# A change to a kernel

A Trainium2 kernel in raw Bass. Each change is traced through the code before it is run; then its result is given, and at the end why.

## The inputs

From the reference program:

~~~python
kernel_name = 'mk_decoder_preln_d2_seqx_r8_a07fb5'
~~~

The reference program's inputs, by name, type and shape:

~~~text
x: float32 [1, 1024, 128]
ctx_768: float32 [1, 6404, 96]
L0_attn_w_q: float32 [128, 128]
L0_attn_w_k: float32 [128, 128]
L0_attn_w_v: float32 [128, 128]
L0_attn_w_o: float32 [128, 128]
L0_xattn_wq: float32 [128, 128]
L0_xattn_bq: float32 [128]
L0_xattn_wk: float32 [96, 128]
L0_xattn_bk: float32 [128]
L0_xattn_wv: float32 [96, 128]
L0_xattn_bv: float32 [128]
L0_xattn_wo: float32 [128, 128]
L0_xattn_bo: float32 [128]
L0_ffn_rw1: float32 [128, 512]
L0_ffn_rb1: float32 [512]
L0_ffn_rw2: float32 [512, 8]
L0_ffn_rb2: float32 [8]
L0_ffn_W1: float32 [8, 128, 512]
L0_ffn_b1: float32 [8, 512]
L0_ffn_W2: float32 [8, 512, 128]
L0_ffn_b2: float32 [8, 128]
L1_attn_Wq: float32 [128, 128]
L1_attn_bq: float32 [128]
L1_attn_Wdown: float32 [128, 32]
L1_attn_bdown: float32 [32]
L1_attn_Wup: float32 [32, 256]
L1_attn_bup: float32 [256]
L1_attn_Wout: float32 [128, 128]
L1_attn_bout: float32 [128]
L1_xattn_w_q: float32 [128, 1024]
L1_xattn_w_kv: float32 [96, 2048]
L1_xattn_w_out: float32 [1024, 128]
L1_xattn_b_out: float32 [128]
L1_ffn_Wg: float32 [128, 8]
L1_ffn_bg: float32 [8]
L1_ffn_W1: float32 [8, 128, 512]
L1_ffn_W2: float32 [8, 512, 128]
L1_ffn_W3: float32 [8, 128, 512]
~~~

## The kernel

This version passes the check below. Parts that the changes do not touch are left out, as marked.

~~~python
from contextlib import ExitStack
import numpy as np
import concourse.bass as bass
from concourse import mybir
from concourse.alu_op_type import AluOpType as ALU
F32, BF16, F32R = mybir.dt.float32, mybir.dt.bfloat16, mybir.dt.float32r
ACT = mybir.ActivationFunctionType
AX = mybir.AxisListType.X
P = 128
T, D = 1024, 128
TT = T // P
HALF = 512
HALVES = T // HALF
HEADS, DH = 16, D // 16
NCTX, DC = 6404, 96
KT = -(-NCTX // P)
NPAD = KT * P
LAST_ROWS = NCTX - (KT - 1) * P
EPS = 1e-5
MASKED = -1e30
GROUP = 4
GROUPS = HEADS // GROUP
PARTS = 3
ONE_ROW = PARTS * 32
DH2 = 64
FF, FC, EXPERTS = 512, 4, 8
LATENT = 32
class Mem:
    def __init__(self, nc, stack, prefix):
        self.nc, self.stack, self.prefix, self.sems = nc, stack, prefix, []
        stack.callback(self.zero_semaphores)
    def zero_semaphores(self):
        if self.sems:
            self.nc.clear_and_free_semaphores(self.sems)
            self.nc.all_engine_barrier()
    def sb(self, name, shape, dtype=F32):
        return self.stack.enter_context(self.nc.sbuf_tensor(f"{self.prefix}_{name}", shape, dtype))
    def sem(self, name):
        self.sems.append(self.nc.alloc_semaphore(name=f"{self.prefix}_{name}"))
        return self.sems[-1]
def chained(engine, sem):
    count = [0]
    def step(instruction):
        count[0] += 1
        instruction.then_inc(sem, 1)
        engine.wait_ge(sem, count[0])
    return step
def flat(t):
    return t.rearrange("p a b -> p (a b)")
# ... lines 50 to 77 left out
        def _(pool):
            pool.memset(power[:, :], -0.5).then_inc(power_set, 1)
            pool.wait_ge(power_set, 1)
            pool.wait_ge(var_ready, 1)
            pool.tensor_tensor(rstd[:, :], var[:, :], power[:, :], ALU.pow).then_inc(rstd_ready, 1)
        @block.tensor
        def _(pe):
            pe.wait_ge(xn_ready, 1)
            for t in range(TT):
                i = pe.transpose(PS[:, t // 4, (t % 4) * P:(t % 4 + 1) * P], xn[:, t, :], ident[:, :])
                if t % 4 == 3:
                    i.then_inc(turned, 1)
        @block.scalar
        def _(act):
            act.wait_ge(turned, 2)
            act.activation(xnT[:, HALF:T], PS[:, 1, :], ACT.Copy).then_inc(copied, 1)
def project_small_heads(nc, name, m, PS, keysT, krows, nkeys, wk, wv, qsrcT, wq, bq, kparts, qparts, Vall):
# ... lines 95 to 97 left out
    with ExitStack() as stack:
# ... lines 99 to 127 left out
        def _(act):
            for n, (kind, c, w) in enumerate(fills):
                act.wait_ge(filled, n + 1)
                if n >= 2:
                    act.wait_ge(part3, n - 1)
                    act.wait_ge(out[n % 2], 16 * PARTS * (n // 2))
                act.activation(biased[:, n % 2, 0:w], PS[:, n % 2, 0:w], ACT.Identity,
                               bias=bq if kind == "q" and bq is not None else 0.0).then_inc(biased_ok, 1)
                act.wait_ge(biased_ok, n + 1)
                act.activation(parts[:, n % 2, 0, 0:w], biased[:, n % 2, 0:w], ACT.Copy).then_inc(part1, 1)
                act.wait_ge(rest1, n + 1)
                act.activation(parts[:, n % 2, 1, 0:w], rest[:, n % 2, 0:w], ACT.Copy).then_inc(part2, 1)
# ... lines 140 to 155 left out
        def _(pool):
            pool.memset(Vall[:, 0:ntiles, :, DH:DH + 1], 1.0).then_inc(ones_set, 1)
            if nkeys % P:
                pool.wait_ge(ones_set, 1)
                pool.memset(Vall[:, ntiles - 1, :, DH:DH + 1], 0.0).then_inc(ones_set, 1)
                pool.wait_ge(ones_set, 2)
                pool.memset(Vall[0:nkeys % P, ntiles - 1, :, DH:DH + 1], 1.0).then_inc(ones_set, 1)
        @block.sync
        def _(sp):
            for n, (kind, c, w) in enumerate(fills):
                sp.wait_ge(part3, n + 1)
                dst = qparts if kind == "q" else kparts
                for j in range(PARTS):
                    sp.dma_start(dst[j, :, c:c + w], parts[:, n % 2, j, 0:w]).then_inc(out[n % 2], 16)
            for b in range(2):
                sp.wait_ge(out[b], 16 * PARTS * ((len(fills) - b + 1) // 2))
def attend_small_heads(nc, name, PS, ident, identb, ones_col, nkeys, kparts, qparts, Vall, O, causal=None):
# ... lines 173 to 175 left out
    WIDE = 4 * HALF
    max_chunks = []
    for j in range(GROUP):
        for qt in range(TT):
# ... lines 180 to 183 left out
    NMAX, NEXP = len(max_chunks), GROUP * ntiles
    def halves(kt):
        return [hf for hf in range(HALVES) if not causal or kt * P < (hf + 1) * HALF]
    last_tile = [max(kt for kt in range(ntiles) if hf in halves(kt)) for hf in range(HALVES)]
    LOADS = 2 * PARTS * PARTS
    PSf = PS[:, :, :].rearrange("p a b -> p (a b)")
    with ExitStack() as stack:
# ... lines 191 to 206 left out
        ZEROS = 5
        @block.gpsimd
        def _(pool):
            pool.memset(Kst[:, :, :], 0.0).then_inc(zeroed, 1)
            pool.memset(Qst[:, :, :], 0.0).then_inc(zeroed, 1)
            pool.memset(Vst[:, :, :, :], 0.0).then_inc(zeroed, 1)
            pool.memset(prob[:, :, :], 0.0).then_inc(zeroed, 1)
            pool.wait_ge(zeroed, 4)
            pool.memset(Kst[ONE_ROW:ONE_ROW + 1, :, 0:nkeys], 1.0).then_inc(zeroed, 1)
            pool.wait_ge(zeroed, ZEROS)
            with pool.Fori(0, GROUPS) as g:
                pool.tensor_copy(Vst[:, :, :, 0:DH + 1],
                                 Vall[:, 0:ntiles, bass.ds(g * GROUP, GROUP), :]).then_inc(staged, 1)
                pool.wait_ge(pv_done, (g + 1) * ntiles)
# ... lines 221 to 223 left out
            def load(rows):
                for j in range(PARTS):
                    for i in range(PARTS):
                        r = 32 * j + 8 * i
                        for part, stack_, src in ((j, Kst, kparts), (i, Qst, qparts)):
                            w = npad if stack_ is Kst else T
                            sp.dma_start(stack_[r:r + DH, :, 0:w], src[part, rows, 0:w].rearrange(
                                "(h d) n -> d h n", d=DH)).then_inc(loaded, 16)
# ... lines 232 to 262 left out
                def weigh(kt):
                    pe.wait_ge(exped, g * NEXP + GROUP * (kt + 1))
                    for hf in halves(kt):
                        for j in range(GROUP):
                            i = pe.matmul(PS[32 * j:32 * j + 32, 6 + hf, :], Vst[:, kt, j, :],
                                          prob[:, (kt % 2) * GROUP + j, hf * HALF:(hf + 1) * HALF],
                                          start=(kt == 0), stop=(kt == last_tile[hf]), tile_position=(0, 32 * j))
                    i.then_inc(pv_done, 1)
# ... lines 271 to 337 left out
def attend_context_heads(nc, name, PS, ident, kparts, qparts, Vall, O):
    scale = 1.0 / float(np.sqrt(DH))
    WIDE = 4 * HALF
    CHUNK = 4
    NCH = -(-KT // CHUNK)
    NEXP = GROUP * KT
    first_items = [(j, qt, k0, min(WIDE, NCTX - k0), k0 // WIDE)
                   for j in range(GROUP) for qt in range(TT) for k0 in range(0, NCTX, WIDE)]
    FIRST_PIECES = -(-NCTX // WIDE)
    items = [(c, j, qt) for c in range(NCH) for j in range(GROUP) for qt in range(TT)]
    NMAX, NFIRST = len(items), len(first_items)
    BEHIND = 5
    PER_STEP = 8
    ORDER = ("max", 0, "max", "max", 1, "max", "half 0", "max", 2, "max", "half 1", "max", 3, "max")
# ... lines 352 to 358 left out
    def width(c):
        return min(CHUNK * P, NCTX - c * CHUNK * P)
    def loads_of(c, n):
        return n * ((NCH + 1 - c % 2) // 2) + (c // 2 + 1)
    PSf = PS[:, :, :].rearrange("p a b -> p (a b)")
    with ExitStack() as stack:
# ... lines 365 to 383 left out
        ZEROS = 5
        @block.gpsimd
        def _(pool):
            pool.memset(Kst[:, :, :], 0.0).then_inc(zeroed, 1)
            pool.memset(Qnext[:, :, :], 0.0).then_inc(zeroed, 1)
            pool.memset(Vst[:, :, :, :], 0.0).then_inc(zeroed, 1)
            pool.wait_ge(zeroed, 4)
            pool.memset(Kst[ONE_ROW:ONE_ROW + 1, :, 0:NCTX], 1.0).then_inc(zeroed, 1)
            pool.wait_ge(zeroed, ZEROS)
            with pool.Fori(0, GROUPS) as g:
                pool.tensor_copy(Vst[:, :, :, 0:DH + 1],
                                 Vall[:, 0:KT, bass.ds(g * GROUP, GROUP), :]).then_inc(staged, 1)
                pool.wait_ge(pv_done, (g + 1) * KT)
        @block.sync
        def _(sp):
            def load(stack_, src, rows, cols, done):
                for j in range(PARTS):
                    for i in range(PARTS):
                        r = 32 * j + 8 * i
                        part = j if stack_ is Kst else i
                        sp.dma_start(stack_[r:r + DH, :, cols], src[part, rows, cols].rearrange(
                            "(h d) n -> d h n", d=DH)).then_inc(done, 16)
            sp.wait_ge(zeroed, ZEROS)
            load(Qnext, qparts, bass.ds(0, GROUP * DH), slice(0, T), q_loaded)
# ... lines 408 to 417 left out
        def _(pe):
            LOADS = 16 * PARTS * PARTS
            def turn(n):
                pe.wait_ge(top_ready, n)
                for j in range(GROUP):
                    if j >= 2:
                        pe.wait_ge(top_negated, (n - 1) * GROUP + (j - 1))
                    for t in range(TT):
                        at = (j % 2) * T + t * P
                        i = pe.matmul(PSf[ONE_ROW:ONE_ROW + 1, at:at + P], top[:, j * TT + t:j * TT + t + 1],
                                      ident[:, :], start=True, stop=True, tile_position=(0, ONE_ROW))
                    i.then_inc(top_turned, 1)
            def group(g, last):
# ... lines 431 to 445 left out
                def score(kt, j):
                    n = kt * GROUP + j
                    if n >= 2:
                        pe.wait_ge(exped, g * NEXP + (n - 1))
                    for hf in range(HALVES):
                        i = pe.matmul(PS[:, 2 * (n % 2) + hf, :], Kst[:, j, kt * P:(kt + 1) * P],
                                      Qst[:, j, hf * HALF:(hf + 1) * HALF], start=True, stop=True)
                    i.then_inc(scored, 1)
                def weigh(kt, hf):
                    if hf == 0:
                        pe.wait_ge(exped, g * NEXP + GROUP * (kt + 1))
                    for j in range(GROUP):
                        i = pe.matmul(PS[32 * j:32 * j + 32, 4 + hf, :], Vst[:, kt, j, :],
                                      prob[:, (kt % 2) * GROUP + j, hf * HALF:(hf + 1) * HALF],
                                      start=(kt == 0), stop=(kt == KT - 1), tile_position=(0, 32 * j))
                    if hf == 1:
                        i.then_inc(pv_done, 1)
                pe.wait_ge(top_negated, (g + 1) * GROUP)
                pe.wait_ge(staged, g + 1)
                for kt in range(KT):
                    todo = [] if last else list(plan[kt])
                    for what in ORDER:
# ... lines 468 to 472 left out
                        elif kt >= 1:
                            weigh(kt - 1, int(what[-1]))
                todo = [] if last else list(left)
                for item in todo[:4]:
                    take_max(item)
# ... lines 478 to 492 left out
            pe.wait_ge(k_loaded, LOADS)
            for n, (j, qt, k0, w, _) in enumerate(first_items):
                if n >= 2:
                    pe.wait_ge(first_reduced, n - 1)
                for k in range(k0, k0 + w, HALF):
                    e = min(HALF, k0 + w - k)
                    at = (n % 2) * WIDE + k - k0
                    i = pe.matmul(PSf[:, at:at + e], Qnext[:, j, qt * P:(qt + 1) * P], Kst[:, j, k:k + e],
                                  start=True, stop=True)
                i.then_inc(first_scored, 1)
# ... lines 503 to 508 left out
            def move(n):
                act.wait_ge(q_loaded, n * (16 * PARTS * PARTS))
                for j in range(GROUP):
                    act.activation(Qst[:, j, :], Qnext[:, j, :], ACT.Copy).then_inc(q_moved, 1)
            def negate(n):
                act.wait_ge(q_moved, n * GROUP)
                for j in range(0, GROUP, 2):
                    act.wait_ge(top_turned, (n - 1) * GROUP + (j + 1))
                    if j >= 2:
                        act.wait_ge(top_negated, (n - 1) * GROUP + j)
                    act.activation(Qst[ONE_ROW:ONE_ROW + 1, j, :], PSf[ONE_ROW:ONE_ROW + 1, 0:T],
                                   ACT.Copy, scale=-1.0).then_inc(top_negated, 1)
# ... lines 521 to 541 left out
        def _(dve):
            def negate(n):
                dve.wait_ge(q_moved, n * GROUP)
                for j in range(1, GROUP, 2):
                    dve.wait_ge(top_turned, (n - 1) * GROUP + (j + 1))
                    dve.wait_ge(top_negated, (n - 1) * GROUP + j)
                    dve.tensor_scalar(Qst[ONE_ROW:ONE_ROW + 1, j, :], PSf[ONE_ROW:ONE_ROW + 1, T:2 * T],
                                      -1.0, None, ALU.mult).then_inc(top_negated, 1)
            def finish(g):
                dve.wait_ge(out_turned, g + 1)
                turned = PSf[:, 6 * HALF:8 * HALF].rearrange("p (t j c) -> p t j c", t=TT, j=GROUP)
                dve.reciprocal(inv[:, :, :], turned[:, :, :, DH:DH + 1].rearrange("p t j c -> p t (j c)")
                               ).then_inc(inverted, 1)
                dve.wait_ge(inverted, g + 1)
                rows = slice(g * 32, g * 32 + 32) if isinstance(g, int) else bass.ds(g * 32, 32)
                dve.tensor_tensor(O[:, :, rows].rearrange("p t (j d) -> p t j d", d=DH),
                                  turned[:, :, :, 0:DH], inv[:, :, :].unsqueeze(3).to_broadcast([P, TT, GROUP, DH]),
                                  ALU.mult).then_inc(normed, 1)
            dve.memset(Qst[:, :, :], 0.0).then_inc(zeroed, 1)
            for n, (j, qt, k0, w, piece) in enumerate(first_items):
                dve.wait_ge(first_scored, n + 1)
                at = (n % 2) * WIDE
                dve.tensor_reduce(top_piece[:, j * TT + qt, piece:piece + 1], PSf[:, at:at + w], AX,
                                  ALU.max).then_inc(first_reduced, 1)
            dve.wait_ge(first_reduced, NFIRST)
# ... lines 567 to 569 left out
            with dve.Fori(0, GROUPS - 1) as g:
                for n, (c, j, qt) in enumerate(items):
                    dve.wait_ge(max_scored, g * NMAX + (n + 1))
                    dve.tensor_reduce(top_piece[:, j * TT + qt, c:c + 1], PS[:, 6 + n % 2, 0:width(c)], AX,
                                      ALU.max).then_inc(max_reduced, 1)
                dve.wait_ge(max_reduced, (g + 1) * NMAX)
# ... lines 576 to 579 left out
def project_out(nc, name, PS, O, x, w, bias_row, ones_row, ident):
    with ExitStack() as stack:
        m = Mem(nc, stack, name)
        OT = m.sb("OT", [P, T])
# ... lines 584 to 586 left out
        def _(pe):
            for t in range(TT):
                i = pe.transpose(PS[:, t // 4, (t % 4) * P:(t % 4 + 1) * P], O[:, t, :], ident[:, :])
                if t % 4 == 3:
                    i.then_inc(turned, 1)
            pe.wait_ge(copied, 2)
            for t in range(TT):
                at = PS[:, 2 + t // 4, (t % 4) * P:(t % 4 + 1) * P]
                i = pe.matmul(at, OT[:, t * P:(t + 1) * P], w, start=True, stop=bias_row is None)
                if bias_row is not None:
                    i = pe.matmul(at, ones_row, bias_row, start=False, stop=True)
            i.then_inc(summed, 1)
        @block.scalar
        def _(act):
            for b in range(2):
                act.wait_ge(turned, b + 1)
                act.activation(OT[:, b * HALF:(b + 1) * HALF], PS[:, b, :], ACT.Copy).then_inc(copied, 1)
        @block.vector
        def _(dve):
            dve.wait_ge(summed, 1)
            dve.tensor_tensor(flat(x[:, :, :]), flat(x[:, :, :]), flat(PS[:, 2:4, :]), ALU.add).then_inc(added, 1)
def attend_over_heads(nc, name, PS, xnT, O, A, ones_row):
    HQ = DH // 2
    with ExitStack() as stack:
# ... lines 611 to 630 left out
        def _(sp):
            for dst, src in ((wq[:, :], A["mla_wq"]), (wdown[:, :], A["mla_wdown"]), (wup[:, :], A["mla_wup"]),
                             (bq[:, :], A["mla_bq"]), (bdown[:, :], A["mla_bdown"]), (trig[:, :, :, :], A["trig"])):
                sp.dma_start(dst, src).then_inc(loaded, 16)
        @block.tensor
        def _(pe):
            pe.wait_ge(loaded, 96)
            for hf in range(HALVES):
                i = pe.matmul(PS[0:LATENT, hf, :], wdown[:, :], xnT[:, hf * HALF:(hf + 1) * HALF],
                              start=True, stop=True)
# ... lines 641 to 653 left out
        def _(act):
# ... lines 655 to 665 left out
            act.activation(a, a, ACT.Exp, scale=1.0 / float(np.sqrt(DH))).then_inc(exped, 1)
        def rope(engine, step, dst, src, a, b, done):
            cos = trig[:, 0, :, :].unsqueeze(2).to_broadcast([P, TT, HEADS, HQ])
            sin = trig[:, 1, :, :].unsqueeze(2).to_broadcast([P, TT, HEADS, HQ])
            x1, x2 = src[:, :, :, 0:HQ], src[:, :, :, HQ:DH]
            step(engine.tensor_tensor(a, x1, cos, ALU.mult))
            step(engine.tensor_tensor(b, x2, sin, ALU.mult))
            step(engine.tensor_tensor(dst[:, :, :, 0:HQ], a, b, ALU.subtract))
            step(engine.tensor_tensor(a, x1, sin, ALU.mult))
            step(engine.tensor_tensor(b, x2, cos, ALU.mult))
            engine.tensor_tensor(dst[:, :, :, HQ:DH], a, b, ALU.add).then_inc(done, 1)
        @block.gpsimd
        def _(pool):
# ... lines 679 to 684 left out
            for n in range(2 * TT):
# ... lines 686 to 688 left out
                if n < TT:
                    pool.tensor_tensor(prod[:, n % 2, :].rearrange("p (h g d) -> p h g d", h=HEADS, g=HEADS),
                                       q[:, t, :, :].unsqueeze(2).to_broadcast([P, HEADS, HEADS, DH]),
                                       k[:, t, :, :].unsqueeze(1).to_broadcast([P, HEADS, HEADS, DH]),
                                       ALU.mult).then_inc(multiplied, 1)
                else:
                    if n == TT:
                        pool.wait_ge(divided, 1)
# ... lines 697 to 705 left out
            raw = raw_q[:, :, :].rearrange("p t (h d) -> p t h d", h=HEADS)
            rope(dve, step, q, raw, t1[:, :, :, :], t2[:, :, :, :], q_ready)
            for t in range(TT):
                dve.wait_ge(multiplied, t + 1)
                dve.tensor_reduce(att[:, t, :, :].rearrange("p h g -> p (h g)"),
                                  prod[:, t % 2, :].rearrange("p (a d) -> p a d", d=DH), AX,
                                  ALU.add).then_inc(reduced, 1)
            dve.wait_ge(reduced, TT)
            rows = att[:, :, :, :].rearrange("p t h g -> p (t h) g")
            topr = top[:, :, :].rearrange("p t h -> p (t h)")
            totr = total[:, :, :].rearrange("p t h -> p (t h)")
            step(dve.tensor_reduce(topr, rows, AX, ALU.max))
            dve.tensor_tensor(rows, rows, topr.unsqueeze(2).to_broadcast([P, TT * HEADS, HEADS]),
                              ALU.subtract).then_inc(shifted, 1)
            dve.wait_ge(exped, 1)
            step(dve.tensor_reduce(totr, rows, AX, ALU.add))
            step(dve.reciprocal(totr, totr))
            dve.tensor_tensor(rows, rows, totr.unsqueeze(2).to_broadcast([P, TT * HEADS, HEADS]),
                              ALU.mult).then_inc(divided, 1)
            for n in range(TT, 2 * TT):
                dve.wait_ge(multiplied, n + 1)
                dve.tensor_reduce(O[:, n - TT, :], prod[:, n % 2, :].rearrange("p (a g) -> p a g", g=HEADS), AX,
                                  ALU.add).then_inc(reduced, 1)
def attend_wide_heads(nc, name, PS, ident, ctxT, xnT, x, O, A, ones_row):
    scale = DH2 ** -0.5
    KF = -(-NPAD // HALF)
    VF = -(-KT // 4)
    MF = -(-NCTX // HALF)
    PAIRS = HEADS // 2
    finish = [("y", k) for k in range(TT // 2)]
    prepare = ([("q", hf) for hf in range(HALVES)] + [("k", f) for f in range(KF)]
               + [("m", qt, f) for qt in range(TT) for f in range(MF)])
    first = prepare + [("next v", 0)]
    def plan_of(last):
        spread = finish + ([] if last else prepare)
        plan = []
        for kt in range(KT):
            items = [("v", f) for f in range(1, VF) if kt == max(1, 4 * f - 3)]
            if kt == 4 * VF - 3 and not last:
                items.append(("next v", 0))
            end = -(-len(spread) * (kt + 1) // STEPS)
            plan.append(items + spread[min(len(spread), -(-len(spread) * kt // STEPS)):min(len(spread), end)])
        return plan
    STEPS = KT - 1
    plans = {last: plan_of(last) for last in (False, True)}
    orders = {last: [item for items in plans[last] for item in items] for last in (False, True)}
    copies_of = {"q": 2, "k": 1, "v": 1, "next v": 1, "m": 0, "y": 0}
    def copies_to(order, i):
        return sum(copies_of[item[0]] for item in order[:i])
    NFIRST, NSIDE = len(first), len(orders[False])
    CFIRST, COPIES = copies_to(first, NFIRST), copies_to(orders[False], NSIDE)
    PSf = PS[:, :, :].rearrange("p a b -> p (a b)")
    SIDE = 6
    with ExitStack() as stack:
        m = Mem(nc, stack, name)
        kA, kB = m.sb("kA", [P, 2, NPAD], F32R), m.sb("kB", [P, 2, NPAD], F32R)
        qA, qB = m.sb("qA", [P, 2, T], F32R), m.sb("qB", [P, 2, T], F32R)
        vals = m.sb("vals", [P, 2, 4, 2 * DH2], F32R)
        wk, wq, wv = m.sb("wk", [DC, 2, P]), m.sb("wq", [P, 2, P]), m.sb("wv", [DC, 2, P])
        wo, bo, ones_col = m.sb("wo", [P, 2, D]), m.sb("bo", [1, D]), m.sb("ones_col", [P, 1])
        prob, prob_sum = m.sb("prob", [P, 2, T]), m.sb("prob_sum", [P, 2, T])
        prob_hi, prob_lo = m.sb("prob_hi", [P, 2, T], F32R), m.sb("prob_lo", [P, 2, T], F32R)
        top_piece, top = m.sb("top_piece", [P, TT, MF]), m.sb("top", [P, TT])
        head_out = flat(O[:, :, :])
        inv, scaled = m.sb("inv", [P, 2, 1]), m.sb("scaled", [P, 2, D])
# ... lines 771 to 773 left out
        high_ready, low_ready, summed = m.sem("high_ready"), m.sem("low_ready"), m.sem("summed")
        side_filled, side_copied, side_freed = m.sem("side_filled"), m.sem("side_copied"), m.sem("side_freed")
        top_ready, top_turned, top_negated = m.sem("top_ready"), m.sem("top_turned"), m.sem("top_negated")
        scored, exped, pv_done, out_copied = m.sem("scored"), m.sem("exped"), m.sem("pv_done"), m.sem("out_copied")
        inverted, multiplied, added = m.sem("inverted"), m.sem("multiplied"), m.sem("added")
        bias_summed, bias_added = m.sem("bias_summed"), m.sem("bias_added")
        block = stack.enter_context(nc.Block())
        def side_base(h):
            return h * NSIDE + NFIRST
        def copies_base(h):
            return h * COPIES + CFIRST
        def buffer(u, kt):
            return (u * KT + kt) % 2
        def value_slot(item, u):
            return ((u + (item[0] == "next v")) * VF + item[1]) % 2
        @block.gpsimd
        def _(pool):
# ... lines 791 to 795 left out
                pool.wait_ge(zeroed, n + 1)
            pool.memset(inv[:, :, :], 1.0).then_inc(out_copied, 1)
            pool.memset(prob_sum[:, 1, :], 1.0).then_inc(summed, 2)
            with pool.Fori(0, PAIRS) as p:
                for u in range(2):
                    h = p * 2 + u
                    for kt in range(KT):
                        rows = P if kt < KT - 1 else LAST_ROWS
                        now = prob[0:rows, buffer(u, kt), :]
                        total = prob_sum[0:rows, u, :]
                        pool.wait_ge(exped, h * KT + (kt + 1))
                        pool.wait_ge(summed, h * KT + (kt + 2))
                        if kt == 0:
                            pool.tensor_tensor(total, now, ones_col[0:rows, :].to_broadcast([rows, T]), ALU.mult).then_inc(summed, 1)
                        else:
                            pool.tensor_tensor(total, total, now, ALU.add).then_inc(summed, 1)
        @block.sync
        def _(sp):
            def load_head(head, u):
                sp.dma_start(wk[:, u, :].unsqueeze(1), A["x1_wk"][:, head, :]).then_inc(w_loaded[u], 16)
                sp.dma_start(wq[:, u, :].unsqueeze(1), A["x1_wq"][:, head, :]).then_inc(w_loaded[u], 16)
            def load_out(head, u):
                sp.dma_start(wo[:, u, :].unsqueeze(1), A["x1_wo"][:, head, :]).then_inc(wo_loaded[u], 16)
            def load_values(cols, u):
                sp.dma_start(wv[:, u, :], A["x1_wv"][:, cols]).then_inc(wv_loaded[u], 16)
            sp.dma_start(bo[:, :], A["x1_bo"]).then_inc(bo_loaded, 16)
            for u in range(2):
                load_head(bass.ds(u, 1), u)
                load_out(bass.ds(u, 1), u)
                load_values(bass.ds(u * DH2, P), u)
            sp.wait_ge(side_filled, HALVES + KF)
            load_head(bass.ds(2, 1), 0)
            used = orders[False].index(("k", KF - 1)) + 1
            values_used = orders[False].index(("v", VF - 1)) + 1
            with sp.Fori(0, PAIRS - 1) as p:
                for u in range(2):
                    sp.wait_ge(side_filled, side_base(p * 2 + u) + used)
                    load_head(bass.ds(2 * p + (u + 3), 1), 1 - u)
                    load_out(bass.ds(2 * p + (u + 2), 1), u)
                    sp.wait_ge(side_filled, side_base(p * 2 + u) + values_used)
                    load_values(bass.ds((2 * p + (u + 2)) * DH2, P), u)
            sp.wait_ge(side_filled, side_base(HEADS - 2) + (orders[False].index(finish[-1]) + 1))
            load_out(bass.ds(HEADS, 1), 0)
            sp.wait_ge(w_loaded[0], 32 * (PAIRS + 1))
        @block.tensor
        def _(pe):
            def side(item, i, base, v):
                bank = SIDE + i % 2
                if i >= 2:
                    pe.wait_ge(side_freed, base + (i - 1))
                if item[0] == "y":
                    for j in range(2):
                        t = 2 * item[1] + j
                        at = j * (D + 1)
                        pe.matmul(PS[:, bank, at:at + D], head_out[:, t * P:(t + 1) * P], wo[:, 1 - v, :],
                                  start=True, stop=True)
                        ins = pe.matmul(PS[:, bank, at + D:at + D + 1], prob_sum[:, v, t * P:(t + 1) * P],
                                        ones_col[:, :], start=True, stop=True)
                elif item[0] == "q":
                    ins = pe.matmul(PS[:, bank, :], wq[:, v, :], xnT[:, item[1] * HALF:(item[1] + 1) * HALF],
                                    start=True, stop=True)
                elif item[0] == "k":
                    c = item[1] * HALF
                    w = min(HALF, NPAD - c)
                    ins = pe.matmul(PS[:, bank, 0:w], wk[:, v, :], ctxT[0:DC, c:c + w], start=True, stop=True)
                elif "v" in item[0]:
                    w = wv[:, v if item[0] == "next v" else 1 - v, :]
                    for t in range(4 * item[1], min(KT, 4 * item[1] + 4)):
                        ins = pe.matmul(PS[:, bank, t % 4 * P:(t % 4 + 1) * P], ctxT[0:DC, t * P:(t + 1) * P], w,
                                        start=True, stop=True)
                else:
                    qt, c = item[1], item[2] * HALF
                    w = min(HALF, NCTX - c)
                    ins = pe.matmul(PS[:, bank, 0:w], qA[:, v, qt * P:(qt + 1) * P], kA[:, v, c:c + w],
                                    start=True, stop=True)
                ins.then_inc(side_filled, 1)
            def turn(n):
                pe.wait_ge(top_ready, n)
                for t in range(TT):
                    i = pe.matmul(PSf[DH2:DH2 + 1, SIDE * HALF + t * P:SIDE * HALF + (t + 1) * P], top[:, t:t + 1],
                                  ident[:, :], start=True, stop=True, tile_position=(0, DH2))
                i.then_inc(top_turned, 1)
            def head(p, u, h, last):
                v = 1 - u
                plan, order = plans[last], orders[last]
                done = [0]
                pe.wait_ge(top_negated, h + 1)
                pe.wait_ge(wo_loaded[u], (p + 1) * 16)
                pe.wait_ge(wv_loaded[u], (p + 1) * 16)
                if not last:
                    pe.wait_ge(w_loaded[v], (p + 1 + u) * 32)
                    pe.wait_ge(wv_loaded[v], (p + 1 + u) * 16)
                def take(item):
                    if item == ("y", 0):
                        pe.wait_ge(out_copied, h + 1)
                        pe.wait_ge(summed, h * KT + 2)
                    if item == ("m", 0, 0):
                        pe.wait_ge(side_freed, side_base(h) + done[0])
                    side(item, done[0], side_base(h), v)
                    done[0] += 1
                def score(kt, hf):
                    at = PS[:, 2 * (kt % 2) + hf, :]
                    pe.matmul(at, kA[:, u, kt * P:(kt + 1) * P], qA[:, u, hf * HALF:(hf + 1) * HALF],
                              start=True, stop=False)
                    return pe.matmul(at, kB[:, u, kt * P:(kt + 1) * P], qB[:, u, hf * HALF:(hf + 1) * HALF],
                                     start=False, stop=True)
                def weigh(kt, part):
                    f, b = kt // 4, buffer(u, kt)
                    for hf in range(HALVES):
                        i = pe.matmul(PS[:, 4 + hf, :], vals[:, value_slot(("v", f), u), kt % 4, :],
                                      part[:, b, hf * HALF:(hf + 1) * HALF],
                                      start=(kt == 0 and part is prob_hi), stop=(kt == KT - 1 and part is prob_lo))
                    return i
                def weigh_high(kt):
                    pe.wait_ge(high_ready, h * KT + (kt + 1))
                    if kt == 0:
                        pe.wait_ge(out_copied, h + 1)
                        pe.wait_ge(side_freed, side_base(h))
                    elif kt % 4 == 0:
                        pe.wait_ge(side_freed, side_base(h) + (order.index(("v", kt // 4)) + 1))
                    weigh(kt, prob_hi)
                def weigh_low(kt):
                    pe.wait_ge(low_ready, h * KT + (kt + 1))
                    weigh(kt, prob_lo).then_inc(pv_done, 1)
                for kt in range(KT):
                    items = list(plan[kt])
                    if kt >= 2:
                        pe.wait_ge(exped, h * KT + (kt - 1))
                    for hf in range(HALVES):
                        i = score(kt, hf)
                        if hf == 1:
                            i.then_inc(scored, 1)
                        if items:
                            take(items.pop(0))
                    if kt >= 1:
                        weigh_high(kt - 1)
                    for item in items:
                        take(item)
                    if kt >= 1:
                        weigh_low(kt - 1)
                weigh_high(KT - 1)
                if not last:
                    turn(h + 2)
                weigh_low(KT - 1)
            pe.wait_ge(zeroed, 5)
            pe.wait_ge(bo_loaded, 16)
            pe.wait_ge(w_loaded[0], 32)
            pe.wait_ge(wv_loaded[0], 16)
            for i, item in enumerate(first):
                if item == ("m", 0, 0):
                    pe.wait_ge(side_freed, HALVES + KF)
                side(item, i, 0, 0)
            turn(1)
            def pair(p, last):
                for u in range(2):
                    head(p, u, p * 2 + u, last and u == 1)
            with pe.Fori(0, PAIRS - 1) as p:
                pair(p, False)
            pair(PAIRS - 1, True)
            pe.wait_ge(out_copied, HEADS + 1)
            pe.wait_ge(summed, HEADS * KT + 2)
            pe.wait_ge(wo_loaded[0], (PAIRS + 1) * 16)
            for i, item in enumerate(finish):
                if i < 2:
                    pe.wait_ge(side_freed, side_base(HEADS - 1) + len(orders[True]))
                side(item, i, side_base(HEADS - 1) + len(orders[True]), 1)
            for t in range(TT):
                i = pe.matmul(PS[:, t // 4, (t % 4) * P:(t % 4 + 1) * P], ones_row, bo[:, :], start=True, stop=True)
            i.then_inc(bias_summed, 1)
        @block.scalar
        def _(act):
            def side(item, i, h, v):
                if not copies_of[item[0]]:
                    return
                bank = SIDE + i % 2
                act.wait_ge(side_filled, (i + 1) if h is None else side_base(h) + (i + 1))
                if item[0] == "q":
                    cols = slice(item[1] * HALF, (item[1] + 1) * HALF)
                    act.activation(qA[:, v, cols], PS[:, bank, :], ACT.Copy).then_inc(side_copied, 1)
                    act.activation(qB[0:DH2, v, cols], PS[0:DH2, bank, :], ACT.Copy).then_inc(side_copied, 1)
                elif item[0] == "k":
                    c = item[1] * HALF
                    w = min(HALF, NPAD - c)
                    act.activation(kA[:, v, c:c + w], PS[:, bank, 0:w], ACT.Copy).then_inc(side_copied, 1)
                else:
                    f = item[1]
                    k = min(4, KT - 4 * f)
                    if h is not None and f != 1:
                        act.wait_ge(pv_done, h * KT + (4 * f - 4 if f else 4 * VF - 4))
                    act.activation(vals[:, value_slot(item, 1 - v), 0:k, 0:DH2],
                                   PS[:, bank, 0:k * P].rearrange("p (t c) -> p t c", t=k)[:, :, 0:DH2],
                                   ACT.Copy).then_inc(side_copied, 1)
            def negate(n, v):
                act.wait_ge(top_turned, n)
                act.activation(qB[DH2:DH2 + 1, v, :], PSf[DH2:DH2 + 1, SIDE * HALF:(SIDE + 2) * HALF], ACT.Copy,
                               scale=-1.0).then_inc(top_negated, 1)
            def head(p, u, h, last):
                plan = plans[last]
                done = 0
                for kt in range(KT):
                    for item in plan[kt][:2]:
                        side(item, done, h, 1 - u)
                        done += 1
                    act.wait_ge(scored, h * KT + (kt + 1))
                    if kt >= 2:
# ... lines 1001 to 1005 left out
                    for item in plan[kt][2:]:
                        side(item, done, h, 1 - u)
                        done += 1
                if not last:
                    negate(h + 2, 1 - u)
# ... lines 1011 to 1013 left out
            act.wait_ge(out_copied, 1)
            for i, item in enumerate(first):
                side(item, i, None, 0)
            negate(1, 0)
            def pair(p, last):
                for u in range(2):
                    head(p, u, p * 2 + u, last and u == 1)
# ... lines 1021 to 1024 left out
        def _(dve):
            def side(item, i, base, copied, outputs, v):
                bank = SIDE + i % 2
                if item[0] == "q":
                    cols = slice(item[1] * HALF, (item[1] + 1) * HALF)
                    dve.wait_ge(side_copied, copied)
                    dve.tensor_tensor(qA[DH2:P, v, cols], PS[DH2:P, bank, :], qA[DH2:P, v, cols].bitcast(F32),
                                      ALU.subtract).then_inc(side_freed, 1)
                elif item[0] == "k":
                    c = item[1] * HALF
                    w = min(HALF, NPAD - c)
                    dve.wait_ge(side_copied, copied)
                    dve.tensor_tensor(kB[0:DH2, v, c:c + w], PS[0:DH2, bank, 0:w],
                                      kA[0:DH2, v, c:c + w].bitcast(F32), ALU.subtract).then_inc(side_freed, 1)
                elif "v" in item[0]:
                    k, slot = min(4, KT - 4 * item[1]), value_slot(item, 1 - v)
                    dve.wait_ge(side_copied, copied)
                    dve.tensor_tensor(vals[:, slot, 0:k, DH2:2 * DH2],
                                      PS[:, bank, 0:k * P].rearrange("p (t c) -> p t c", t=k)[:, :, 0:DH2],
                                      vals[:, slot, 0:k, 0:DH2].bitcast(F32), ALU.subtract).then_inc(side_freed, 1)
                elif item[0] == "m":
                    qt, f = item[1], item[2]
                    w = min(HALF, NCTX - f * HALF)
                    dve.wait_ge(side_filled, base + (i + 1))
                    dve.tensor_reduce(top_piece[:, qt, f:f + 1], PS[:, bank, 0:w], AX, ALU.max).then_inc(side_freed, 1)
                else:
                    k = item[1]
                    y = PS[:, bank, 0:2 * (D + 1)].rearrange("p (u c) -> p u c", u=2)
                    dve.wait_ge(side_filled, base + (i + 1))
                    dve.reciprocal(inv[:, :, :], y[:, :, D:D + 1]).then_inc(inverted, 1)
                    dve.wait_ge(inverted, outputs + (k + 1))
                    dve.tensor_tensor(scaled[:, :, :], y[:, :, 0:D], inv[:, :, :].to_broadcast([P, 2, D]),
                                      ALU.mult).then_inc(side_freed, 1)
                    dve.wait_ge(side_freed, base + (i + 1))
                    dve.tensor_tensor(x[:, 2 * k:2 * k + 2, :], x[:, 2 * k:2 * k + 2, :], scaled[:, :, :],
                                      ALU.add).then_inc(added, 1)
                    dve.wait_ge(added, outputs + (k + 1))
            def maximum(freed):
                dve.wait_ge(side_freed, freed)
                dve.tensor_reduce(top[:, :], top_piece[:, :, :], AX, ALU.max).then_inc(top_ready, 1)
            dve.wait_ge(out_copied, 1)
            for i, item in enumerate(first):
                side(item, i, 0, copies_to(first, i + 1), None, 0)
            maximum(NFIRST)
            def low(h, u, kt):
                b = buffer(u, kt)
                dve.wait_ge(exped, h * KT + (kt + 1))
                dve.tensor_tensor(prob_lo[:, b, :], prob[:, b, :], prob_hi[:, b, :].bitcast(F32),
                                  ALU.subtract).then_inc(low_ready, 1)
            def pair(p, last):
                for u in range(2):
                    h = p * 2 + u
                    end = last and u == 1
                    done = 0
                    for kt in range(KT):
                        if kt >= 1:
                            low(h, u, kt - 1)
                        for item in plans[end][kt]:
                            side(item, done, side_base(h), copies_base(h) + copies_to(orders[end], done + 1),
                                 h * len(finish), 1 - u)
                            done += 1
                    if not end:
                        maximum(side_base(h) + NSIDE)
                    low(h, u, KT - 1)
            with dve.Fori(0, PAIRS - 1) as p:
                pair(p, False)
            pair(PAIRS - 1, True)
            for i, item in enumerate(finish):
                side(item, i, side_base(HEADS - 1) + len(orders[True]), None, HEADS * len(finish), 1)
            dve.wait_ge(bias_summed, 1)
            dve.tensor_tensor(flat(x[:, :, :]), flat(x[:, :, :]), flat(PS[:, 0:2, :]), ALU.add).then_inc(bias_added, 1)
def experts(nc, name, PS, ident, xn, xnT, x, A, ones_row, second):
    W = 3
    with ExitStack() as stack:
# ... lines 1099 to 1106 left out
        w2 = m.sb("w2", [P, 2, FC, D])
        w3 = m.sb("w3", [P, 2, FF]) if second else None
        hid = m.sb("hid", [P, FC, T])
        act_a = m.sb("act_a", [P, 2, HALF])
# ... lines 1111 to 1123 left out
        FILLS = FC * HALVES
        n_small = 2 if second else 5
        @block.sync
        def _(sp):
            sp.dma_start(bias_g[:, :], A[name + "_bg"]).then_inc(small, 16)
            if second:
                sp.dma_start(wg[:, 0, :], A[name + "_wg"]).then_inc(small, 16)
            else:
                for dst, src in ((wg[:, :, :], "_wg"), (rw1[:, :], "_rw1"), (rb1[:, :], "_rb1"),
                                 (b2[:, :, :], "_b2")):
                    sp.dma_start(dst, A[name + src]).then_inc(small, 16)
            def load(e, u):
                sp.dma_start(w1[:, u, :].unsqueeze(1), A[name + "_w1"][:, e, :]).then_inc(w_loaded[u], 16)
                sp.dma_start(w2[:, u, :, :].unsqueeze(1), A[name + "_w2"][:, e, :, :]).then_inc(w_loaded[u], 16)
                if second:
                    sp.dma_start(w3[:, u, :].unsqueeze(1), A[name + "_w3"][:, e, :]).then_inc(w_loaded[u], 16)
                else:
                    sp.dma_start(b1[:, u, :].unsqueeze(1), A[name + "_b1"][:, e, :]).then_inc(w_loaded[u], 16)
            load(bass.ds(0, 1), 0)
# ... lines 1143 to 1148 left out
        def _(pool):
            for e in range(EXPERTS):
                pool.memset(order[:, :, e:e + 1], float(EXPERTS - e)).then_inc(order_set, 1)
        @block.tensor
        def _(pe):
            pe.wait_ge(small, 16 * n_small)
            if not second:
                for n in range(FILLS):
                    c, hf = n // HALVES, n % HALVES
                    if n >= 4:
                        pe.wait_ge(r_done, n - 3)
# ... lines 1160 to 1162 left out
            for t in range(TT):
                at = PS[:, 4, t * EXPERTS:(t + 1) * EXPERTS]
                for c in range(1 if second else FC):
                    src = xnT if second else router[:, c, :]
                    pe.matmul(at, src[:, t * P:(t + 1) * P], wg[:, c, :], start=(c == 0), stop=False)
                i = pe.matmul(at, ones_row, bias_g[:, :], start=False, stop=True)
            i.then_inc(sc_filled, 1)
            pe.wait_ge(gated, 1)
            with pe.Fori(0, EXPERTS // 2) as i2:
                for u in range(2):
                    e = i2 * 2 + u
                    pe.wait_ge(w_loaded[u], (i2 + 1) * (16 * W))
                    if second:
# ... lines 1176 to 1179 left out
                        pe.wait_ge(xs_copied, e + 1)
                    src = xsT if second else xnT
                    for n in range(FILLS):
                        c, hf = n // HALVES, n % HALVES
                        ring = 2 if second else 4
                        if n >= ring:
                            pe.wait_ge(h_done, e * FILLS + (n - ring + 1))
# ... lines 1187 to 1204 left out
        def _(act):
            if not second:
                act.wait_ge(small, 16 * n_small)
                for n in range(FILLS):
                    c, hf = n // HALVES, n % HALVES
                    act.wait_ge(r_filled, n + 1)
                    act.activation(router[:, c, hf * HALF:(hf + 1) * HALF], PS[:, n % 4, :], ACT.Relu,
# ... lines 1212 to 1236 left out
            def wide(a):
                return a[:, :].unsqueeze(2).to_broadcast(full)
# ... lines 1239 to 1283 left out
def decoder(nc, A, out):
    with ExitStack() as stack:
        m = Mem(nc, stack, "k")
        PS = stack.enter_context(nc.psum_tensor("PS", [P, 8, HALF], F32))
        x, xn, xnT = m.sb("x", [P, TT, D]), m.sb("xn", [P, TT, D]), m.sb("xnT", [P, T])
        O = m.sb("O", [P, TT, D])
# ... lines 1290 to 1293 left out
        kparts = nc.dram_tensor("kparts", (PARTS, P, NPAD), BF16, kind="Internal").ap()
        qparts = nc.dram_tensor("qparts", (PARTS, P, T), BF16, kind="Internal").ap()
        kparts0 = nc.dram_tensor("kparts0", (PARTS, P, T), BF16, kind="Internal").ap()
        qparts0 = nc.dram_tensor("qparts0", (PARTS, P, T), BF16, kind="Internal").ap()
# ... lines 1298 to 1307 left out
                def _(sp):
                    sp.dma_start(x[:, :, :], A["x"].rearrange("(t p) d -> p t d", p=P)).then_inc(loaded, 16)
                    sp.dma_start(w[:, :, :], A["self_w"]).then_inc(loaded, 16)
                    sp.dma_start(ctxT[:, :], A["ctxT"]).then_inc(loaded, 16)
                    sp.wait_ge(loaded, 48)
# ... lines 1313 to 1344 left out
                def _(sp):
                    for dst, src in ((w[:, :, :], "x0_w"), (wkv[:, :, :], "x0_wkv"), (bq[:, :], "x0_bq"),
                                     (bo[:, :], "x0_bo")):
                        sp.dma_start(dst, A[src]).then_inc(loaded, 16)
                    sp.wait_ge(loaded, 64)
# ... lines 1350 to 1365 left out
                def _(sp):
                    sp.dma_start(wout[:, :], A["mla_wout"]).then_inc(loaded, 16)
                    sp.dma_start(bout[:, :], A["mla_bout"]).then_inc(loaded, 16)
                    sp.wait_ge(loaded, 32)
# ... lines 1370 to 1380 left out
            def _(sp):
                sp.dma_start(out.rearrange("o (t p) d -> p (o t) d", p=P), x[:, :, :]).then_inc(stored, 16)
                sp.wait_ge(stored, 16)
def layouts(i):
    def arr(n):
        return np.asarray(i[n])
    def rows(a, c):
        return a.reshape(c, P, -1).transpose(1, 0, 2)
# ... lines 1389 to 1394 left out
    def twice(w):
        w = w.reshape(w.shape[0], HEADS, DH2)
        return np.concatenate([np.concatenate([w, w], axis=2), z((w.shape[0], 1, 2 * DH2), np.float32)], axis=1)
# ... lines 1398 to 1422 left out
def kernel(**inputs):
# ... lines 1424 to 1427 left out
    for name, a in layouts(inputs).items():
        a = np.ascontiguousarray(a)
        arrays[f"in_{name}"] = a
        A[name] = nc.dram_tensor(f"in_{name}", a.shape, mybir.dt.from_np(a.dtype), kind="ExternalInput").ap()
    out = nc.dram_tensor("out_x", (1, T, D), F32, kind="ExternalOutput").ap()
# ... lines 1433 to 1436 left out
~~~

## The check

Each version is built for the chip and then run in the instruction-level simulator with its race detector on. The run must end, and the outputs must be finite and agree with the reference within bounds. A version can fail by a data race, a semaphore race, a deadlock, NaN or inf, wrong values, a read of memory that it has not written, or a refusal by the build. The simulator fills memory that was never written with NaN and refuses most reads of bytes that still belong to an earlier tile.

## Change 1, to the kernel above

~~~diff
--- before.py
+++ after.py
@@ -733,8 +733,10 @@
     MF = -(-NCTX // HALF)
     PAIRS = HEADS // 2
     finish = [("y", k) for k in range(TT // 2)]
-    prepare = ([("q", hf) for hf in range(HALVES)] + [("k", f) for f in range(KF)]
-               + [("m", qt, f) for qt in range(TT) for f in range(MF)])
+    prepare = [("q", hf) for hf in range(HALVES)] + [("k", 0)]
+    for f in range(KF):
+        prepare += [("k", f + 1)] if f + 1 < KF else []
+        prepare += [("m", qt, f) for qt in range(TT)]
     first = prepare + [("next v", 0)]
     def plan_of(last):
         spread = finish + ([] if last else prepare)
@@ -823,7 +825,7 @@
                 load_head(bass.ds(u, 1), u)
                 load_out(bass.ds(u, 1), u)
                 load_values(bass.ds(u * DH2, P), u)
-            sp.wait_ge(side_filled, HALVES + KF)
+            sp.wait_ge(side_filled, first.index(("k", KF - 1)) + 1)
             load_head(bass.ds(2, 1), 0)
             used = orders[False].index(("k", KF - 1)) + 1
             values_used = orders[False].index(("v", VF - 1)) + 1
@@ -889,8 +891,6 @@
                     if item == ("y", 0):
                         pe.wait_ge(out_copied, h + 1)
                         pe.wait_ge(summed, h * KT + 2)
-                    if item == ("m", 0, 0):
-                        pe.wait_ge(side_freed, side_base(h) + done[0])
                     side(item, done[0], side_base(h), v)
                     done[0] += 1
                 def score(kt, hf):
@@ -942,8 +942,6 @@
             pe.wait_ge(w_loaded[0], 32)
             pe.wait_ge(wv_loaded[0], 16)
             for i, item in enumerate(first):
-                if item == ("m", 0, 0):
-                    pe.wait_ge(side_freed, HALVES + KF)
                 side(item, i, 0, 0)
             turn(1)
             def pair(p, last):
~~~

### Trace

1. The diff, hunk by hunk.
 - `prepare` becomes q0, q1, k0, then for each f: k(f+1) if it exists, and m(0..7, f). This touches the order of items on PSUM banks 6 and 7, `kA`, `kB`, `qA`, `top_piece`, `side_filled`, `side_copied` and `side_freed`.
 - SP's first `side_filled` wait becomes `first.index(("k", KF - 1)) + 1`.
 - `take` loses the `side_freed` wait before ("m",0,0).
 - The prologue loop loses `side_freed >= HALVES + KF`.

2. Constants. KT = 51, NPAD = 6528, KF = 13, MF = 13, VF = 13. The new `prepare` has 3 + 12 + 8·13 = 119 items, and the old one had 2 + 13 + 104 = 119. Nothing is lost or repeated, so NFIRST = 120, NSIDE and COPIES keep their values. Every k(f+1) sits at index 3 + 9f, and k12 is at 102.

3. Does the prologue's first m read finished operands without the removed wait? The order is q0=0, q1=1, k0=2, k1=3, m(0,0)=4. `if i >= 2: pe.wait_ge(side_freed, base + (i - 1))` gives 3 at i=4. DVE alone increments `side_freed` here, once per item in order. Value 3 means that q0, q1 and k0 are subtracted, each after `dve.wait_ge(side_copied, copied)`. So ACT's `kA` columns 0:512 and both halves of `qA`, low rows included, are complete. The margin is exactly one item, and it holds.

4. Middle trip: k2 is at 12 and m(0,1) at 13, which waits for 12 and so covers items 0 to 11, including k1 at 3. Last trip: m(0,12) is at 111 and waits for 110; k12 at 102 is covered. It reads 6144:6404, inside the 6144:6528 written. Each later m has a larger index.

5. Inside a head the order is y0..y3 and then `prepare`, with v items interleaved. Can a v item shorten a distance? It only adds an index between neighbours, so k0 stays at least two before m(0,0) and q1 at least three. `side_base(h) + (i-1)` counts all kinds in the same order, because PE, ACT and DVE walk the same `plan`. That closes the removal in `take`.

6. Is another hazard opened by running m beside k(f+1)? ACT writes `kA` chunk f+1 and DVE writes `kB` chunk f+1, while PE reads `kA` chunk f and `qA`; the bytes are disjoint. Banks: item i uses 6 + i%2, and item i+2 fills it only after item i is freed. For a k item the freeing DVE read follows ACT's copy, so neither reader of the bank is still active.

7. `side_copied` targets: DVE waits `copies_to(first, i + 1)`. For k1 at 3 that is 2+2+1+1 = 6, which is ACT's running total after k1. In heads `copies_to(orders[end], done + 1)` follows the new order too. m has 0 copies and ACT returns at once.

8. Could the later k items deadlock the ACT split of `plan[kt][:2]` before the exp and `[2:]` after? With 123 spread items over 50 steps there are 2 or 3 per kt, plus a v at times. PE issues the first two items around the two scores, before `weigh_high(kt - 1)`. They need only items of kt-1 freed, which DVE does after `low(kt - 2)`. A third item needs item 0 of this kt freed; DVE reaches it after `low(kt - 1)`, whose exp is in ACT's earlier iteration. A k in any position fits this. ACT lines 1001-1005 are left out, but they are unchanged.

9. SP's wait is 102 + 1 = 103: `wk[:,0]` and `wq[:,0]` are last read by k12, so `load_head(bass.ds(2, 1), 0)` follows it. In heads `used` is computed from the order. k12 is spread item 106, at kt=43, before v12 at kt=45, so both SP waits are reachable. Head 1 waits `w_loaded[0] >= 64`, which SP's issued load meets. PE's earlier waits on 32 precede it through `side_filled`. y items come before k12, so `wo[:,u]` is also free.

10. `top_piece[:, qt, f]` is written once per pair, and `maximum` waits for all NFIRST or NSIDE items freed. `turn` then reuses banks 6 and 7 after `top_ready`, and scores of the next head wait on `top_negated`. So `kB` and `qB` are complete by then.

11. Weighing: no fault was found. The riskiest new access is m(0,0) reading `kA` chunk 0 two items after k0; `pe.wait_ge(side_freed, base + (i - 1))` closes it. The forecast is a pass.

Verdict before the run: it passes the check (chance of passing: 95 in 100).

### Result

The version passed the check.

## Why change 1 passed

A near version failed with a data race:

~~~text
RaceCondition: Single-core race (core 0)
READ(att2_wk) without proper synchronization with prior op WRITE(att2_wk) that updates att2_w_loaded0 to 48, but this READ only waited on att2_w_loaded0 >= 32 since its last clear or decrement (3186 increments before that are not counted). The prior op is SDMA packets on HWDGE queue of SP (qSPDynamicHW) engines 0,1,2,3,4,5,6,7,8,9,10,11,12,13,14,15 (#578 on engine 0).
[cut]
~~~

From that version to this one:

~~~diff
--- before.py
+++ after.py
@@ -826,5 +826,5 @@
                 load_out(bass.ds(u, 1), u)
                 load_values(bass.ds(u * DH2, P), u)
-            sp.wait_ge(side_filled, HALVES + KF)
+            sp.wait_ge(side_filled, first.index(("k", KF - 1)) + 1)
             load_head(bass.ds(2, 1), 0)
             used = orders[False].index(("k", KF - 1)) + 1
~~~

The reorder moves the last reader of the first head's `wk[:, 0, :]`. In the old order q0, q1 and k0 to k12 filled positions 0 to 14, so `HALVES + KF` = 15 meant that all had been issued and filled. In the new order k12 is at position 102. SP must wait for 103 before `load_head(bass.ds(2, 1), 0)` overwrites the weights, and `first.index(("k", KF - 1)) + 1` gives that.

The near version keeps 15. Position 14 is one of the m items of f = 1, and k2 at 12 is the last k item already filled. k3 to k12 still have to read `wk[:, 0, :]`. The message fits: the new write raises `att2_w_loaded0` from 32 to 48, while the READ has only `pe.wait_ge(w_loaded[0], 32)` behind it. The message names `att2_wk` but not the k item; likely it is one of k3 to k12.

The other risk, the removed `side_freed` waits, is closed by the code. At m(0,0), position 4, `pe.wait_ge(side_freed, base + (i - 1))` asks for 3, so q0, q1 and k0 are complete. Later k chunks lie at least nine positions before their m items of qt 0. The rule is the code's own counting of items. The message confirms it for the weight load.

On a chip. No chip run of this version is shown, and a pass in the simulator leaves that open.

The trace in hindsight. The forecast was right. Step 9 decided it: 102 + 1 = 103 puts the reload behind k12. Its words "`wk[:,0]` and `wq[:,0]` are last read by k12" are false for `wq`: its last reader in the first pass is q1, at position 1; only `wk` is read by k12. The wait covers both. Steps 3 to 5 close the removed waits, and the indices 3, 12, 102 and 111 recount correctly, as does kt = 43 for k12. Step 8 leaned partly on the left-out ACT lines for the exp; the pass settles in the simulator that no deadlock follows.

To carry over. When work items of a shared queue are reordered, recompute every wait that counts items by position, the DMA queue's waits before overwriting weights included, against the new position of the last reader.
